# A change to a kernel

A Trainium2 kernel in raw Bass. Each change is traced through the code before it is run; then its result is given, and at the end why.

## The inputs

From the reference program:

~~~python
kernel_name = 'mk_adaln_d1_jaxref_r4_f00bca'
_drawn_inputs = setup_inputs
def setup_inputs(seed: int=0):
    np.random.seed(seed)
    _w = jnp.asarray
    def _L0_attn_setup():
        import jax, jax.numpy as jnp
        import numpy as np
        EPS = 1e-08
        def _combine(c1, c2):
            a1, b1 = c1
            a2, b2 = c2
            return (a1 * a2, a2 * b1 + b2)
        key = jax.random.key(seed)
        ks = jax.random.split(key, 5)
        B, S, D = (4, 512, 256)
        H = 2 * D
        x = jax.random.normal(ks[0], (B, S, D), dtype=jnp.float32)
        rms_scale = jnp.ones((D,), dtype=jnp.float32)
        split_scale = jax.random.uniform(ks[1], (D,), dtype=jnp.float32)
        W_K = jax.random.normal(ks[2], (D, H), dtype=jnp.float32) * D ** (-0.5)
        W_ugg = jax.random.normal(ks[3], (D, 3 * H), dtype=jnp.float32) * D ** (-0.5)
        W_out = jax.random.normal(ks[4], (H, D), dtype=jnp.float32) * H ** (-0.5)
        return {'x': x, 'rms_scale': rms_scale, 'split_scale': split_scale, 'W_K': W_K, 'W_ugg': W_ugg, 'W_out': W_out}
    _L0_attn_in = _L0_attn_setup()
    def _L0_ffn_setup():
        import jax, jax.numpy as jnp
        import numpy as np
        N_EMBED = 256
        FFN_HIDDEN = 1024
        NUM_EXPERTS = 8
        TOP_K = 2
        key = jax.random.key(seed)
        ks = jax.random.split(key, 8)
        d, f, E = (N_EMBED, FFN_HIDDEN, NUM_EXPERTS)
        s_d = 1.0 / np.sqrt(d)
        s_f = 1.0 / np.sqrt(f)
        return {'x': jax.random.normal(ks[0], (2, 512, d), dtype=jnp.float32), 'Wg': jax.random.uniform(ks[1], (d, E), jnp.float32, -s_d, s_d), 'bg': jax.random.uniform(ks[2], (E,), jnp.float32, -s_d, s_d), 'W1': jax.random.uniform(ks[3], (E, d, f), jnp.float32, -s_d, s_d), 'b1': jax.random.uniform(ks[4], (E, f), jnp.float32, -s_d, s_d), 'W2': jax.random.uniform(ks[5], (E, f, d), jnp.float32, -s_f, s_f), 'b2': jax.random.uniform(ks[6], (E, d), jnp.float32, -s_f, s_f)}
    _L0_ffn_in = _L0_ffn_setup()
    _L0_c = _w((lambda *s: np.random.randn(*s).astype(np.float32) * 0.05)(4, 256))
    _L0_wmod = _w((lambda *s: np.random.randn(*s).astype(np.float32) * 0.05)(256, 6 * 256) * 256 ** (-0.5))
    _d = {'L0_attn_x': _L0_attn_in['x'], 'L0_attn_rms_scale': _L0_attn_in['rms_scale'], 'L0_attn_split_scale': _L0_attn_in['split_scale'], 'L0_attn_W_K': _L0_attn_in['W_K'], 'L0_attn_W_ugg': _L0_attn_in['W_ugg'], 'L0_attn_W_out': _L0_attn_in['W_out'], 'L0_ffn_Wg': _L0_ffn_in['Wg'], 'L0_ffn_bg': _L0_ffn_in['bg'], 'L0_ffn_W1': _L0_ffn_in['W1'], 'L0_ffn_b1': _L0_ffn_in['b1'], 'L0_ffn_W2': _L0_ffn_in['W2'], 'L0_ffn_b2': _L0_ffn_in['b2'], 'L0_c': _L0_c, 'L0_wmod': _L0_wmod}
    _x0 = _d['L0_attn_x']
    _d['L0_attn_x'] = jax.random.normal(jax.random.fold_in(jax.random.key(seed), 1), (4, 1024, 256), dtype=_x0.dtype)
    del _x0
    return _d
def setup_inputs(seed=0):
    import zlib
    import numpy as np
    out = dict(_drawn_inputs(seed))
    spreads = {'L0_attn_rms_scale': (1.0, 0.6)}
    factors = {'L0_attn_split_scale': 4.433,
     'L0_attn_W_K': 8.0,
     'L0_ffn_bg': 8.0,
     'L0_ffn_b1': 25.42,
     'L0_ffn_b2': 8.0}
    for name, (base, spread) in spreads.items():
        noise = np.random.default_rng([zlib.crc32(name.encode()), seed]).standard_normal(out[name].shape)
        drawn = base * np.exp(spread * noise) if base else spread * noise
        out[name] = jnp.asarray(drawn.astype(out[name].dtype))
    for name, factor in factors.items():
        out[name] = (out[name] * factor).astype(out[name].dtype)
    return out
~~~

## The kernel

This version passes the check below. Parts that the changes do not touch are left out, as marked.

~~~python
from contextlib import ExitStack
import concourse.bass as bass
from concourse import mybir
F32 = mybir.dt.float32
F32R = mybir.dt.float32r
BF16 = mybir.dt.bfloat16
I32 = mybir.dt.int32
ALU = mybir.AluOpType
ACT = mybir.ActivationFunctionType
AX = mybir.AxisListType.X
D = 256
H = 512
# ... lines 13 to 20 left out
NB = 4
TOK = NG * T
CAP = TOK
MAGIC = 0x5F3759DF
NE0, NE = 5, 8
SPARE = E * CAP + E * 256
SENT = 16 * 8
# ... lines 28 to 37 stand in the diff
    "x2_summed", "x2_mean", "x2_squared", "x2_stats", "x2_scaled", "x2_scaled_last", "h2_ready", "h2_ready_last", "h2_turned", "h2t_copied", "logits_done",
    "chosen", "ranked", "ranks_read", "places_ready", "sent0", "sent4", "sent5", "sent6", "counted", "first_bound", "second_bound",
    "total_counted", "counts_ready", "gate_diff", "gate_sigmoid", "weights_ready", "pad_places", "pads_sent0",
    "pads_sent1", "few_ready", "pads_done", "meta_made", "meta_copied", "gb_loaded", "tick_pool", "tick_sp",
    "raw_loaded0", "raw_loaded1", "split_high1", "split_high2", "split_low1", "split_low2", "rows_loaded",
    "rows_turned", "rows_high", "rows_low", "layer1_done", "gelu_done", "hidden_low", "layer2_done", "y_taken",
    "y_ready", "y_sent0", "y_sent1", "dve_a", "dve_b", "dve_c", "dve_d", "act_own", "pool_own",
)
def build(nc, x, rms, split, W_K, W_ugg, W_out, Wg, bg, W1, b1, W2, b2, c, wmod, out):
# ... lines 47 to 53 left out
    with ExitStack() as ctx:
        def sb(stack, name, shape, dt=F32):
            return stack.enter_context(nc.sbuf_tensor(name, shape, dt))
# ... lines 57 to 60 left out
        ident = sb(ctx, "ident", [128, 128])
# ... lines 62 to 66 left out
        sv = sb(ctx, "sv", [128, 2])
# ... lines 68 to 78 left out
        rin = sb(ctx, "rin", [128, 2, 4])
# ... lines 80 to 109 left out
        tp = [ctx.enter_context(nc.psum_tensor(f"tp{i}", [128, 512], F32)) for i in range(2)]
        mm = [ctx.enter_context(nc.psum_tensor(f"mm{i}", [128, 512], F32)) for i in range(4)]
# ... lines 112 to 120 left out
        xb, hb = [None] * 3, [None] * 4
        xh, xl, wog = [None, None], [None, None], [None, None]
        SH, SL = [None, None], [None, None]
        with ExitStack() as gone:
            sqj = sb(gone, "sqj", [128, 4, D])
            wo = sb(gone, "wo", [128, 4, D])
            wog[0] = sb(gone, "wog0", [128, 4, D])
            xb[2] = sb(gone, "xb2", [128, 4, D])
            hb[0] = sb(gone, "hb0", [128, 4, D])
            hb[1] = sb(gone, "hb1", [128, 4, D])
            xb[0] = sb(gone, "xb0", [128, 4, D])
            xnb = sb(gone, "xnb", [128, 4, D])
            xh[0] = sb(gone, "xh0", [128, 2, T], F32R)
            xl[0] = sb(gone, "xl0", [128, 2, T], F32R)
# ... lines 135 to 140 left out
        with ExitStack() as mixing:
            WH = sb(mixing, "WH", [128, 2, 2048], F32R)
            WL = sb(mixing, "WL", [128, 2, 2048], F32R)
            xh[1] = sb(mixing, "xh1", [128, 2, T], F32R)
            xl[1] = sb(mixing, "xl1", [128, 2, T], F32R)
            xb[1] = sb(mixing, "xb1", [128, 4, D])
            hb[2] = sb(mixing, "hb2", [128, 4, D])
# ... lines 148 to 151 left out
            hb[3] = sb(mixing, "hb3", [128, 4, D])
# ... lines 153 to 169 left out
        wat = wraw[0].rearrange("p (c n) -> p c n", c=2)
# ... lines 171 to 177 left out
        rowsT = tp[0][:, :].rearrange("p (k t) -> p k t", k=2)
        dump = iof[:, 180:196].rearrange("p (j e) -> p j e", j=2)
        S = {name: ctx.enter_context(nc.semaphore("s_" + name)) for name in SEMAPHORES}
        own = {"dve_a": 0, "dve_b": 0, "dve_c": 0, "act_own": 0, "pool_own": 0}
# ... lines 182 to 184 left out
        def bc(ap, j):
            return ap.unsqueeze(1).to_broadcast([128, j, ap.shape[-1]])
        def link(e, ins, name):
            own[name] += 1
            ins.then_inc(S[name], 1)
            e.wait_ge(S[name], own[name])
        def lk(e, ins, name):
            own[name] += 1
            n = own[name]
            ins.then_inc(S[name], 1)
            yield
            e.wait_ge(S[name], n)
        def weave(*chains):
            live = list(chains)
            while live:
                for chain in list(live):
                    if next(chain, "done") == "done":
                        live.remove(chain)
        def some(n, *chains):
            for _ in range(n):
                for chain in chains:
# ... lines 206 to 213 stand in the diff
            return routing(g)[:, 0:4 * E]
        def at_places(g):
            return routing(g)[:, 128:128 + 4 * E]
        def at_base(g):
            return routing(g)[:, 160:160 + E]
        def at_totals():
            return tp[1][:, 256:256 + E]
        def early(i):
            return 0 if i < NE0 else 1
        def split_high(e, n, q):
            r = slice(q * 512, (q + 1) * 512)
# ... lines 225 to 229 left out
            else:
                e.activation(SH[n % 2][:, r], wraw[n % 2][:, r], ACT.Copy).then_inc(done, 1)
        def split_low(e, n, q):
            r = slice(q * 512, (q + 1) * 512)
            e.wait_ge(S["split_high1" if q < 4 else "split_high2"], 4 * n + q % 4 + 1)
            e.tensor_tensor(SL[n % 2][:, r], wraw[n % 2][:, r], SH[n % 2][:, r].bitcast(F32), ALU.subtract)\
# ... lines 236 to 244 left out
        def count_of(e, rs, n):
            k, half = (e.alloc_register(f"{name}{n}") for name in ("tiles", "half"))
            e.reg_alu(half, rs[n // (E // 2)], 5 * (n % (E // 2)), ALU.logical_shift_right)
            e.reg_alu(k, half, 1, ALU.logical_shift_right)
            e.reg_alu(k, k, 15, ALU.bitwise_and)
            e.reg_alu(half, half, 1, ALU.bitwise_and)
            return e.snap(k, min_val=1, max_val=CAP // TE - 1), half
        def more_tiles(e, rs, n, tile):
            k, half = count_of(e, rs, n)
            with e.Fori(0, k):
                tile(False, 2)
            with e.If_ne(half, 0):
# ... lines 257 to 287 left out
        def sp_program(e):
# ... lines 289 to 296 left out
            e.dma_start(xb[0][:, :, :], rows(x_rows, 0)).then_inc(S["x_loaded0"], 16)
            e.dma_start(vrow[0:64, :], b1.rearrange("e (f p) -> (e f) p", p=128)).then_inc(S["vec_loaded"], 16)
            e.dma_start(vrow[64:66, :], rms.rearrange("(c p) -> c p", p=128)).then_inc(S["vec_loaded"], 16)
            e.dma_start(vrow[66:68, :], split.rearrange("(c p) -> c p", p=128)).then_inc(S["vec_loaded"], 16)
            e.dma_start(vrow[68:76, :], c.rearrange("b (c p) -> (b c) p", p=128)).then_inc(S["vec_loaded"], 16)
            e.dma_start(wmod_sb[:, :, 0:512], wmod[:, 0:512].rearrange("(c p) n -> p c n", p=128))\
                .then_inc(S["wmod_loaded"], 16)
# ... lines 304 to 314 stand in the diff
            e.wait_ge(S["mod_written"], 16)
            e.dma_start(mb[:, 0, 2 * D:6 * D], modd[0, 2 * D:6 * D].partition_broadcast(128))\
                .then_inc(S["mod_loaded0"], 16)
            for b in range(1, 3):
                e.dma_start(mb[:, b, :], modd[b, :].partition_broadcast(128)).then_inc(S[f"mod_loaded{b}"], 16)
            e.wait_ge(S["zero_made"], 1)
            for n in range(E):
                e.dma_start(Xd[n * CAP:n * CAP + 128, :], zfill).then_inc(S["pads_zeroed"], 16)
            e.dma_start(Xd[SPARE:SPARE + 128, 0:D], zfill[:, 0:D]).then_inc(S["pads_zeroed"], 16)
            e.wait_ge(S["meta_made"], 4)
# ... lines 325 to 331 stand in the diff
                e.wait_ge(S["x2_ready"], g + 1)
                e.dma_start(rows(out_rows, g), x2b[:, g % 2, :, :]).then_inc(S[f"x2_stored{g % 2}"], 16)
            for g in range(NG):
                if g == 3:
                    e.wait_ge(S["h2_ready"], 2)
                    e.dma_start(mb[:, 0, :], modd[3, :].partition_broadcast(128)).then_inc(S["mod_loaded0"], 16)
                if g + 3 < NG:
# ... lines 339 to 376 left out
            e.wait_ge(S["main_done"], 16 * (NG - 1))
# ... lines 378 to 436 left out
        def pool_program(e):
            e.memset(ident[:, :], 0.0).then_inc(S["const_made"], 1)
# ... lines 439 to 442 left out
            e.affine_select(out=ident[:, :], in_=ident[:, :], compare_op=ALU.not_equal, fill=1.0, base=0,
# ... lines 444 to 469 left out
            e.wait_ge(S["vec_copied"], 1)
            e.tensor_tensor(sv[:, :], vT[:, 64:66], vT[:, 66:68], ALU.mult).then_inc(S["scale_made"], 1)
# ... lines 472 to 486 left out
            def ln1_modulate(g):
                b = g // 2
                if b == 0:
                    e.wait_ge(S["mod0_copied"], 2)
                else:
                    e.wait_ge(S[f"mod_loaded{b % 3}"], 16 * (b // 3 + 1))
                e.wait_ge(S["x_scaled"], g + 1)
                hg = hb[g % 4][:, :, :]
                link(e, e.tensor_tensor(hg, hg, bc(mod(b, 1), 4), ALU.mult), "pool_own")
                if g >= 2:
                    beside(g - 2, 2)
                e.tensor_tensor(hg, hg, bc(mod(b, 0), 4), ALU.add).then_inc(S["h_ready"], 1)
            def gate_wout(b):
                e.wait_ge(S["wout_loaded"], 16)
                e.wait_ge(S[f"mod_loaded{b % 3}"], 16 * (b // 3 + 1))
                past(e, "projected", 8 * (b - 1))
                e.tensor_tensor(wog[b % 2][:, :, :], wo[:, :, :], bc(mod(b, 2), 4), ALU.mult)\
                    .then_inc(S["wout_gated"], 1)
            def gate_h(g):
# ... lines 506 to 511 stand in the diff
                e.tensor_tensor(hg, hg, xb[g % 3][:, :, :], ALU.add).then_inc(S["hx_ready"], 1)
            def ln2_modulate(g):
                b = g // 2
                e.wait_ge(S["x2_scaled"], g + 1)
                hv = h2all[:, 4 * g:4 * g + 4, 0:D]
                link(e, e.tensor_tensor(hv, hv, bc(mod(b, 4), 4), ALU.mult), "pool_own")
                if g + 1 < NG - 1:
                    beside(g + 1, 3)
                e.tensor_tensor(hv, hv, bc(mod(b, 3), 4), ALU.add).then_inc(S["h2_ready"], 1)
            def ln2_modulate_half(half):
                g = NG - 1
                b = g // 2
                e.wait_ge(S["x2_scaled_last"], half + 1)
                for j in range(4 * g + 2 * half, 4 * g + 2 * half + 2):
                    hv = h2all[:, j, 0:D]
                    link(e, e.tensor_tensor(hv, hv, mod(b, 4), ALU.mult), "pool_own")
                    i = e.tensor_tensor(hv, hv, mod(b, 3), ALU.add)
                i.then_inc(S["h2_ready_last"], 1)
            def send(g, half):
                for n in range(4 * half, 4 * half + 4):
# ... lines 532 to 588 left out
            e.wait_ge(S["main_done"], 16 * (NG - 1))
# ... lines 590 to 642 left out
                    else:
                        grow("y_sent0", 16)
                if n:
                    tile(True, 2)
                more_tiles(e, ks, n, tile)
            due("gb_loaded", 32)
            due("y_sent0")
# ... lines 650 to 660 stand in the diff
            def ln1_scale(g):
                e.wait_ge(S["x_stats"], g + 1)
                past(e, "x2_ready", g - 3)
# ... lines 664 to 675 stand in the diff
                e.wait_ge(S["rms_ready"], g + 1)
                past(e, "xn_turned", 2 * g)
                for j in range(4):
                    i = e.activation(xnb[:, j, :], hb[g % 4][:, j, :], ACT.Copy, scale=rin[:, g % 2, j:j + 1])
                i.then_inc(S["xn_ready"], 1)
            def xn_high(g):
                for k in range(2):
                    e.wait_ge(S["xn_turned"], 2 * g + k + 1)
                    past(e, "main_done", 16 * (g - 1))
                    e.activation(xh[g % 2][:, k, :], tp[k][:, :], ACT.Copy).then_inc(S["xn_high"], 1)
            def gates_in(g, hc):
# ... lines 687 to 689 left out
                link(e, e.activation(kb[:, hc, 0:1], kb[:, hc, T:T + 1] if g % 2 else zcol[:, :], ACT.Copy), "act_own")
                e.wait_ge(S["main_done"], 4 * n + 1)
                e.activation(kb[:, hc, 1:T + 1], mm[0][:, :], ACT.Sigmoid).then_inc(S["k_ready"], 1)
                e.wait_ge(S["main_done"], 4 * n + 2)
                past(e, "u_gated", n - 1)
                e.activation(sgi[:, n % 2, :], mm[1][:, :], ACT.Sigmoid).then_inc(S["in_gated"], 1)
            def gate_out(g, hc):
                n = 4 * g + hc
                e.wait_ge(S["main_done"], 4 * n + 4)
                e.activation(mm[3][:, :], mm[3][:, :], ACT.Sigmoid).then_inc(S["out_gated"], 1)
# ... lines 700 to 707 left out
            def ln2_scale(g):
                e.wait_ge(S["x2_stats"], g + 1)
                e.wait_ge(S["pads_zeroed"], 16 * (E + 2))
                for j in range(4):
                    scale, bias = (rsn2[:, g % 2, q, j:j + 1] for q in range(2))
                    i = e.activation(h2all[:, 4 * g + j, 0:D], x2b[:, g % 2, j, :], ACT.Identity, scale=scale, bias=bias)
                i.then_inc(S["x2_scaled"], 1)
            def ln2_scale_half(half):
                g = NG - 1
                e.wait_ge(S["x2_stats"], NG)
                for j in range(2 * half, 2 * half + 2):
                    scale, bias = (rsn2[:, g % 2, q, j:j + 1] for q in range(2))
                    i = e.activation(h2all[:, 4 * g + j, 0:D], x2b[:, g % 2, j, :], ACT.Identity, scale=scale, bias=bias)
                i.then_inc(S["x2_scaled_last"], 1)
                if half:
                    e.sem_inc(S["x2_scaled"], 1)
            def h2t_copy(g):
                past(e, "logits_done", g)
                for k in range(2):
                    e.wait_ge(S["h2_turned"], 2 * g + k + 1)
                    e.activation(h2T[:, k, :], tp[k][:, :], ACT.Copy).then_inc(S["h2t_copied"], 1)
            def h2t_copy_half(g, half):
                past(e, "logits_done", g)
                e.wait_ge(S["h2_turned"], 2 * g + half + 1)
                e.activation(h2T[:, :, half * 256:(half + 1) * 256], tp[1][:, :].rearrange("p (k t) -> p k t", k=2), ACT.Copy)\
                    .then_inc(S["h2t_copied"], 1)
            def gate_sigmoid(g):
# ... lines 735 to 738 left out
                else:
                    e.activation(sgw[:, :, :], exw[:, :, :], ACT.Tanh, scale=0.5).then_inc(S["gate_sigmoid"], 1)
            def high_rows():
                due("rows_turned", 1)
                e.activation(fh[:, :, :], rowsT, ACT.Copy).then_inc(S["rows_high"], 1)
            e.wait_ge(S["const_made"], 4)
            e.activation(gl[:, :], zcol[:, :], ACT.Sigmoid)
            e.wait_ge(S["vec_turned"], 1)
            e.activation(vT[:, :], tp[0][:, 0:76], ACT.Copy).then_inc(S["vec_copied"], 1)
# ... lines 748 to 763 stand in the diff
                    h2t_copy(g - 2)
                gate_out(g, 0)
                if g == NG - 1:
                    e.wait_ge(S["projected"], 4 * (NG - 2))
                    e.wait_ge(S["hx_ready"], NG - 1)
                    for q in range(4, 8):
                        split_high(e, 0, q)
# ... lines 771 to 776 left out
                if g == 0:
                    ln1_square(1)
                elif g + 1 < NG:
                    ln1_xn(g + 1)
# ... lines 781 to 790 left out
                if g == 0:
                    ln1_xn(1)
# ... lines 793 to 796 left out
                if g + 1 < NG:
                    xn_high(g + 1)
# ... lines 799 to 801 left out
                if g + 2 < NG:
                    ln1_square(g + 2)
# ... lines 804 to 807 left out
            def gelu(n, f, parts):
                c_ = slice(0, 128 * parts)
# ... lines 810 to 812 left out
                e.activation(hh[:, f, c_], mm[f % 4][:, c_], ACT.Gelu_apprx_tanh, bias=bias)
                e.activation(mm[f % 4][:, c_], mm[f % 4][:, c_], ACT.Gelu_apprx_tanh, bias=bias)\
# ... lines 815 to 851 left out
            for n in range(E):
                def tile(first, parts):
                    for f in range(NF):
                        gelu(n, f, parts)
                        if first and n + 1 < E and f >= 4:
                            split_high(e, n + 1, f)
                    high_rows()
                if n:
                    tile(True, 2)
# ... lines 861 to 874 stand in the diff
                    for k in range(2):
                        for t, (a, b) in enumerate(((WH, xh), (WH, xl), (WL, xh))):
                            i = e.matmul(mm[q][:, :], a[:, k, c0:c0 + 128], b[g % 2][:, k, :],
                                         start=(k == 0 and t == 0), stop=(k == 1 and t == 2))
                    i.then_inc(S["main_done"], 1)
            def main(g, hc):
                main_part(g, hc, 0)
                main_part(g, hc, 1)
            def turn_xn(g):
                e.wait_ge(S["xn_ready"], g + 1)
                e.wait_ge(S["vec_copied"], 1)
                past(e, "xn_low", 2 * g)
                past(e, "ranks_read", g - 2)
                for k in range(2):
                    for j in range(4):
                        i = e.transpose(tp[k][:, j * 128:(j + 1) * 128], xnb[:, j, k * 128:(k + 1) * 128], ident[:, :])
                    i.then_inc(S["xn_turned"], 1)
            def project(g, hc):
# ... lines 893 to 897 left out
                for j in range(4):
                    i = e.matmul(yb[j // 2][:, (j % 2) * D:(j % 2 + 1) * D], og[:, n % 2, j * 128:(j + 1) * 128],
                                 wog[(g // 2) % 2][:, hc, :], start=(hc == 0 and j % 2 == 0), stop=(hc == 3),
                                 skip_group_check=True)
                i.then_inc(S["projected"], 1)
            def turn_h2(g):
                e.wait_ge(S["h2_ready"], g + 1)
                e.wait_ge(S["xn_low"], 2 * min(g + 3, NG))
                past(e, "ranks_read", g)
                for k in range(2):
                    for j in range(4):
                        i = e.transpose(tp[k][:, j * 128:(j + 1) * 128],
                                        h2all[:, 4 * g + j, k * 128:(k + 1) * 128], ident[:, :])
                    i.then_inc(S["h2_turned"], 1)
            def turn_h2_half(g, half):
                if g == NG - 1:
                    e.wait_ge(S["h2_ready_last"], half + 1)
# ... lines 915 to 917 left out
                e.wait_ge(S["h2t_copied"], 2 * g + half)
                for k in range(2):
                    for j in range(2):
                        i = e.transpose(tp[1][:, k * 256 + j * 128:k * 256 + (j + 1) * 128],
                                        h2all[:, 4 * g + 2 * half + j, k * 128:(k + 1) * 128], ident[:, :])
# ... lines 923 to 932 left out
            def rank(g):
# ... lines 934 to 938 left out
                e.matmul(o, upper[:, :], flat, start=True, stop=False, skip_group_check=True)
                for q in range(1, 4):
                    e.matmul(o[:, E * q:4 * E], ones[:, :], flat[:, 0:E * (4 - q)], start=False, stop=False,
                             skip_group_check=True)
                i = e.matmul(o, ones[:, :], bc(csum[:, :], 4), start=False, stop=True, skip_group_check=True)
                if g in (NG - 3, NG - 2):
                    i = e.matmul(at_base(g), ones[:, :], csum[:, :], start=True, stop=True, skip_group_check=True)
                if g == NG - 1:
                    for j in range(4):
                        e.matmul(at_totals(), ones[:, :], selb[:, j, :], start=(j == 0), stop=False, skip_group_check=True)
                    i = e.matmul(at_totals(), ones[:, :], csum[:, :], start=False, stop=True, skip_group_check=True)
                i.then_inc(S["ranked"], 1)
            def turn():
                due("rows_loaded", 32)
                for k in range(2):
                    for j in range(2):
                        i = e.transpose(rowsT[:, k, j * 128:(j + 1) * 128], xin[:, j, k * 128:(k + 1) * 128], ident[:, :])
                i.then_inc(S["rows_turned"], 1)
            def layer1(n, f):
# ... lines 958 to 960 left out
                for k in range(2):
                    for t, (a, b) in enumerate(((w1h, fh), (w1h, fl), (w1l, fh))):
                        i = e.matmul(mm[f % 4][:, 0:TE], a[:, k, f * 128:(f + 1) * 128], b[:, k, :],
                                     start=(k == 0 and t == 0), stop=(k == 1 and t == 2))
                i.then_inc(S["layer1_done"], 1)
            def layer2(n, f, parts):
# ... lines 967 to 969 left out
                for j in range(parts):
                    for t, (a, b) in enumerate(((hh, w2h), (hh, w2l), (hl, w2h))):
                        i = e.matmul(yb[0][:, j * D:(j + 1) * D], a[:, f, j * 128:(j + 1) * 128], b[:, f, :],
                                     start=(f == 0 and j == 0 and t == 0), stop=(f == NF - 1 and t == 2),
                                     skip_group_check=True)
# ... lines 975 to 977 left out
            e.transpose(tp[0][:, 0:76], vrow[:, :], ident[0:76, 0:76]).then_inc(S["vec_turned"], 1)
            e.wait_ge(S["c_silu"], 1)
            e.wait_ge(S["wmod_loaded"], 16)
            for to, c0 in ((mm[3], D), (yb[0], 0)):
                for k in range(2):
                    i = e.matmul(to[:, 0:D], scT[:, k, 0:1].to_broadcast([128, 128]), wmod_sb[:, k, c0:c0 + D],
                                 start=(k == 0), stop=(k == 1))
                i.then_inc(S["mod_made"], 1)
            for n in range(3):
                if n == 1:
                    e.wait_ge(S["wmod2_loaded"], 16)
                for k in range(2):
# ... lines 990 to 996 stand in the diff
                if g >= 2:
                    turn_h2(g - 2)
                main_part(g, 0, 1)
                if g >= 1:
                    project(g - 1, 3)
                if g >= 2:
                    logits(g - 2)
# ... lines 1004 to 1013 left out
                else:
                    turn_xn(g + 1)
# ... lines 1016 to 1022 left out
            for i in range(NE):
# ... lines 1024 to 1027 left out
                for f in range(NF):
                    if i == 0 and f < 4:
                        emptied, _ = KINDS[f]
# ... lines 1031 to 1080 left out
        def dve_program(e):
            due, grow, to_registers = counter(e, "dve", ("gelu_done", "rows_high", "layer2_done", "y_taken", "y_sent0", "y_sent1",
                                                         "rows_loaded", "gb_loaded", "dve_d"))
            def rsqrt(v, y, a):
                yield from lk(e, e.tensor_scalar(a.bitcast(I32), v.bitcast(I32), 1, None, ALU.logical_shift_right), "dve_a")
                yield from lk(e, e.tensor_scalar(y.bitcast(I32), a.bitcast(I32), -1, MAGIC, ALU.mult, ALU.add), "dve_a")
                for _ in range(3):
                    yield from lk(e, e.tensor_tensor(a, y, y, ALU.mult), "dve_a")
                    yield from lk(e, e.scalar_tensor_tensor(a, a, -0.5, v, ALU.mult, ALU.mult), "dve_a")
                    yield from lk(e, e.scalar_tensor_tensor(y, a, 1.5, y, ALU.add, ALU.mult), "dve_a")
            def moments(src, q, y, free, free_n, ready):
                for j in range(4):
                    i = e.bn_stats(bst[:, q, j, :], src[:, j, :])
                yield from lk(e, i, "dve_a")
                for j in range(4):
                    i = e.bn_aggr(mv[:, q, j, :], bst[:, q, j, :])
                yield from lk(e, i, "dve_a")
                v, a = nt[:, 2 * q, :], nt[:, 2 * q + 1, :]
                yield from lk(e, e.tensor_scalar(v, mv[:, q, :, 1], 1e-5, None, ALU.add), "dve_a")
# ... lines 1100 to 1103 left out
            def ln1_stats(g):
                e.wait_ge(S[X_LOADED[g % 3]], 16 * (g // 3 + 1))
                yield from moments(xb[g % 3][:, :, :], 0, rsn[:, g % 2, :, :], "x_scaled", g - 1, "x_stats")
            def ln1_norm(g):
                e.wait_ge(S["h_squared"], g + 1)
                v, y, a, d = (nt[:, q, :] for q in range(4, 8))
                yield from lk(e, e.tensor_scalar(v, ss[:, g % 2, :], 1.0 / D, 1e-34, ALU.mult, ALU.max), "dve_a")
                yield from rsqrt(v, y, a)
                yield from lk(e, e.tensor_tensor(d, v, y, ALU.mult), "dve_a")
# ... lines 1113 to 1123 stand in the diff
                    yield from lk(e, e.scalar_tensor_tensor(t, m, -1.0, m, ALU.mult, ALU.max), name)
                    yield from lk(e, e.tensor_scalar(m, m, 0.0, 2.0, ALU.is_ge, ALU.mult), name)
                    yield from lk(e, e.tensor_scalar(t, t, 0.25, None, ALU.max), name)
                    yield from lk(e, e.scalar_tensor_tensor(m, m, -1.0, t, ALU.add, ALU.mult), name)
                e.wait_ge(S["mod_copied"], 3)
                for n in (1, 4):
                    m = modr[:, n * D:(n + 1) * D]
                    e.tensor_scalar(m, m, 1.0, None, ALU.add)
                weave(guard(2, mtmp[:, 0, :], "dve_a"), guard(5, mtmp[:, 1, :], "dve_b"))
                e.sem_inc(S["mod_guarded"], 1)
            def xn_low(g):
                for k in range(2):
                    e.wait_ge(S["xn_high"], 2 * g + k + 1)
                    e.tensor_tensor(xl[g % 2][:, k, :], tp[k][:, :], xh[g % 2][:, k, :].bitcast(F32), ALU.subtract)\
                        .then_inc(S["xn_low"], 1)
            def low_rows():
                due("rows_high", 1)
                e.tensor_tensor(fl[:, :, :], rowsT, fh[:, :, :].bitcast(F32), ALU.subtract).then_inc(S["rows_low"], 1)
# ... lines 1142 to 1144 left out
            def recur(g, hc):
                n = 4 * g + hc
                e.wait_ge(S["in_gated"], n + 1)
                e.wait_ge(S["main_done"], 4 * n + 3)
                e.tensor_tensor(mm[2][:, :], mm[2][:, :], sgi[:, n % 2, :], ALU.mult).then_inc(S["u_gated"], 1)
                e.wait_ge(S["k_ready"], n + 1)
                e.wait_ge(S["u_gated"], n + 1)
                e.scalar_tensor_tensor(mm[2][:, :], kb[:, hc, 1:T + 1], 1.0, mm[2][:, :], ALU.subtract, ALU.mult)\
                    .then_inc(S["w_ready"], 1)
                e.wait_ge(S["w_ready"], n + 1)
                e.tensor_tensor_scan(ob[:, :], kb[:, hc, 0:T], mm[2][:, :], cy[:, hc:hc + 1] if g % 2 else 0.0,
# ... lines 1156 to 1159 left out
                e.tensor_tensor(og[:, n % 2, :], ob[:, :], mm[3][:, :], ALU.mult).then_inc(S["o_gated"], 1)
                if g % 2 == 0:
                    link(e, e.tensor_copy(cy[:, hc:hc + 1], ob[:, T - 1:T]), "dve_a")
            def add_y(g):
# ... lines 1164 to 1169 left out
                for j in range(4):
                    i = e.scalar_tensor_tensor(x2b[:, g % 2, j, :], hb[g % 4][:, j, :], 1.0,
                                               yb[j // 2][:, (j % 2) * D:(j % 2 + 1) * D], ALU.mult, ALU.subtract,
# ... lines 1173 to 1176 left out
            def ln2_stats(g):
# ... lines 1178 to 1180 left out
                yield from lk(e, e.tensor_scalar(v, sm2[:, 2, :], 1.0 / D, 1e-5, ALU.mult, ALU.add), "dve_a")
# ... lines 1182 to 1184 left out
            def top2(g):
# ... lines 1186 to 1195 left out
                yield from lk(e, e.tensor_tensor(Lg[:, :, :], at_logits(g).rearrange("p (j e) -> p j e", j=4),
                                                 bc(bgb[:, :], 4), ALU.add), "dve_b")
# ... lines 1198 to 1205 left out
                e.tensor_tensor(exw[:, :, 0:E], Lg[:, :, :], wide(m1), ALU.subtract)
                yield
                e.tensor_tensor(exw[:, :, E], m2, m1, ALU.subtract).then_inc(S["gate_diff"], 1)
# ... lines 1209 to 1263 left out
            def pads_go(n0, n1):
                t, x_, v = (prex[:, q, :, n0:n1] for q in range(1, 4))
                dmp = dump[:, :, n0:n1]
                link(e, e.tensor_tensor(t, x_, dmp, ALU.subtract), "dve_a")
                link(e, e.tensor_tensor(t, t, v, ALU.mult), "dve_a")
                link(e, e.tensor_tensor(t, t, dmp, ALU.add), "dve_a")
                e.tensor_scalar(prei[:, :, n0:n1], t, float(DW // MW), float(D // MW), ALU.mult, ALU.add)\
                    .then_inc(S["pad_places"], 1)
            def pads():
                x_, v = prex[:, 2, :, :], prex[:, 3, :, :]
                link(e, e.tensor_tensor(x_, rt[:, 2, 0:2, :], tq.unsqueeze(2).to_broadcast([128, 2, E]), ALU.subtract),
                     "dve_a")
                link(e, e.tensor_tensor(v, x_, ebase[:, 0:2, :], ALU.is_ge), "dve_a")
                link(e, e.scalar_tensor_tensor(v, selb[:, 0:2, :], 0.5, v, ALU.is_lt, ALU.mult), "dve_a")
                pads_go(0, 1)
            def pads_where():
                a, x_, v = (prex[:, q, :, :] for q in (0, 2, 3))
                link(e, e.tensor_tensor(a, ebase[:, 0:2, :], bc(nf[:, 0, :], 2), ALU.add), "dve_a")
                link(e, e.tensor_tensor(a, x_, a, ALU.is_ge), "dve_a")
                link(e, e.tensor_tensor(v, v, a, ALU.mult), "dve_a")
                pads_go(1, E)
            def counts():
                yield from lk(e, e.tensor_scalar(nf[:, 1, :], nf[:, 0, :], -128.0, None, ALU.add), "dve_a")
                e.tensor_scalar(nmint[:, :], nf[:, 1, :], 0.0, None, ALU.max).then_inc(S["counts_ready"], 1)
                yield
                yield from lk(e, e.tensor_reduce(kf3[:, 2:3], nf[:, 1, :], AX, ALU.min), "dve_a")
                e.tensor_scalar(few[:, :], kf3[:, 2:3], 0.0, None, ALU.is_lt).then_inc(S["few_ready"], 1)
                yield
            def tile_counts():
                e.tensor_scalar(less[:, 0:1], bounds[:, 5:6], float(TE), None, ALU.subtract)
                yield
                yield from lk(e, e.tensor_scalar(less[:, 1:2], bounds[:, 9:10], float(CAP), None, ALU.subtract), "dve_a")
                yield from lk(e, e.tensor_tensor(nf[:, :, 0:2], nf[:, :, 0:2], bc(less[:, :], 2), ALU.subtract), "dve_a")
                yield from lk(e, e.tensor_tensor(ncmp[:, :, :, :], nf[:, :, :].unsqueeze(3).to_broadcast([128, 2, E, 14]),
                                                 thr.unsqueeze(1).to_broadcast([128, 2, E, 14]), ALU.is_gt), "dve_a")
                yield from lk(e, e.tensor_reduce(kf2[:, :, :], ncmp[:, :, :, :], AX, ALU.add), "dve_a")
                yield from lk(e, e.scalar_tensor_tensor(kf2[:, 0, :], kf2[:, 0, :], 2.0, kf2[:, 1, :], ALU.add, ALU.add), "dve_a")
                yield from lk(e, e.tensor_tensor(kf2[:, 0, :], kf2[:, 0, :], iof[:, 196:204], ALU.mult), "dve_a")
                yield from lk(e, e.tensor_reduce(kf3[:, 0:2], kf2[:, 0, :].rearrange("p (h i) -> p h i", h=2), AX, ALU.add), "dve_a")
                e.tensor_copy(kpk[:, :], kf3[:, 0:2]).then_inc(S["counts_ready"], 1)
                yield
# ... lines 1305 to 1322 stand in the diff
                    weave(ln1_stats(1))
                elif g + 2 < NG:
                    weave(ln1_stats(g + 2), ln1_norm(g + 1))
                elif g + 1 < NG:
                    weave(ln1_norm(g + 1))
                else:
                    e.wait_ge(S["x2_ready"], NG - 2)
# ... lines 1330 to 1343 left out
                if g + 1 < NG:
                    xn_low(g + 1)
                else:
                    e.wait_ge(S["xn_turned"], 2 * NG)
# ... lines 1348 to 1356 left out
            def hidden(f, parts):
                w_ = slice(0, 128 * parts)
                due("gelu_done", 1)
                e.tensor_tensor(hl[:, f, w_], mm[f % 4][:, w_], hh[:, f, w_].bitcast(F32), ALU.subtract)\
# ... lines 1361 to 1376 left out
            def result(b2row, parts, fresh):
                due("layer2_done", NF)
                e.tensor_tensor(ytmp[:, 0:parts, :], yb[0][:, 0:parts * D].rearrange("p (j d) -> p j d", j=parts),
                                bc(b2row, parts), ALU.add).then_inc(S["y_taken"], 1)
# ... lines 1381 to 1392 left out
            e.wait_ge(S["main_done"], 16 * NG)
# ... lines 1394 to 1397 left out
            for i in range(NE):
# ... lines 1399 to 1402 left out
                for f in range(NF):
# ... lines 1404 to 1408 left out
                    if i == 0 and f in (3, 4):
                        some(3, choice)
                    if i == 0 and f >= 5:
                        some(2, choice, spread)
                    if i == 1 and f == 0:
                        weave(spread)
                    if i == 1 and f >= 2:
                        some(2, places)
                        some(1, shares)
# ... lines 1418 to 1421 left out
                    if i == 2 and f >= 3:
                        some(3, second)
                    if i == 3 and f in range(1, 7):
                        some(2, last_places)
                        some(1, last_shares)
# ... lines 1427 to 1432 left out
                    if i == 5 and f < 5:
                        some(2, loops)
# ... lines 1435 to 1440 left out
                if i == 0:
                    weave(choice)
                    some(4, spread)
# ... lines 1444 to 1504 left out
~~~

## The check

Each version is built for the chip and then run in the instruction-level simulator with its race detector on. The run must end, and the outputs must be finite and agree with the reference within bounds. A version can fail by a data race, a semaphore race, a deadlock, NaN or inf, wrong values, a read of memory that it has not written, or a refusal by the build. The simulator fills memory that was never written with NaN and refuses most reads of bytes that still belong to an earlier tile.

## Change 1, to the kernel above

~~~diff
--- before.py
+++ after.py
@@ -28,10 +28,11 @@
 KINDS = (("k_ready", 0), ("in_gated", 2), ("scanned", 1), ("o_gated", 3))
 X_LOADED = ("x_loaded0", "x_loaded1", "x_loaded2")
 SEMAPHORES = (
-    "x_loaded0", "x_loaded1", "x_loaded2", "wk_loaded", "wugg_loaded", "wout_loaded", "wmod_loaded", "wmod2_loaded",
+    "x_loaded0", "x_loaded1", "x_loaded2", "wk_loaded", "wugg_loaded1", "wugg_loaded2", "wugg_loaded3", "wout_loaded", "wmod_loaded", "wmod2_loaded",
     "vec_loaded", "gate_loaded", "b2_loaded0", "b2_loaded1", "const_made", "iota_made", "vec_turned", "vec_copied", "c_sigmoid",
     "c_silu", "scale_made", "mod_made", "mod0_copied", "mod_copied", "mod_guarded", "mod_written", "mod_loaded0",
     "mod_loaded1", "mod_loaded2", "zero_made", "pads_zeroed", "w_high", "w_low", "wout_gated",
+    "x_first_scaled", "h_first", "xn_first_ready", "xn_first_turned", "xn_first_high", "xn_first_low",
     "x_stats", "x_scaled", "h_ready", "h_squared", "rms_ready", "xn_ready", "xn_turned", "xn_high", "xn_low",
     "hx_ready", "main_done", "in_gated", "k_ready", "out_gated", "u_gated", "w_ready", "scanned",
     "o_gated", "projected", "x2_ready", "x2_stored0", "x2_stored1",
@@ -206,8 +207,10 @@
                     next(chain, None)
         def mod(b, n):
             return mb[:, b % 3, n * D:(n + 1) * D]
-        def kinds_of(part):
-            return slice(0, H) if part == 0 else slice(H, 4 * H)
+        def kind_of(q):
+            return slice(KINDS[q][1] * H, (KINDS[q][1] + 1) * H)
+        def by_half(half):
+            return tp[half][:, :].rearrange("p (k t) -> p k t", k=2)
         def routing(g):
             return tp[0 if g < NG - 2 else 1]
         def at_logits(g):
@@ -304,11 +307,14 @@
             e.dma_start(wat[:, :, 0:H], W_K.rearrange("(c p) n -> p c n", p=128)).then_inc(S["wk_loaded"], 16)
             e.dma_start(wmod_sb[:, :, 512:1536], wmod[:, 512:1536].rearrange("(c p) n -> p c n", p=128))\
                 .then_inc(S["wmod2_loaded"], 16)
-            e.dma_start(wat[:, :, H:4 * H], W_ugg.rearrange("(c p) n -> p c n", p=128)).then_inc(S["wugg_loaded"], 16)
-            e.dma_start(wo[:, :, :], W_out.rearrange("(c p) n -> p c n", p=128)).then_inc(S["wout_loaded"], 16)
+            for q in range(1, 4):
+                c0 = (KINDS[q][1] - 1) * H
+                e.dma_start(wat[:, :, kind_of(q)], W_ugg[:, c0:c0 + H].rearrange("(c p) n -> p c n", p=128))\
+                    .then_inc(S[f"wugg_loaded{q}"], 16)
             e.dma_start(wg[:, :, :], Wg.rearrange("(c p) n -> p c n", p=128)).then_inc(S["gate_loaded"], 16)
             e.dma_start(bgb[:, :], bg.partition_broadcast(128)).then_inc(S["gate_loaded"], 16)
             e.dma_start(xb[1][:, :, :], rows(x_rows, 1)).then_inc(S["x_loaded1"], 16)
+            e.dma_start(wo[:, :, :], W_out.rearrange("(c p) n -> p c n", p=128)).then_inc(S["wout_loaded"], 16)
             e.dma_start(xb[2][:, :, :], rows(x_rows, 2)).then_inc(S["x_loaded2"], 16)
             e.wait_ge(S["mod_guarded"], 1)
             e.dma_start(modd, modr).then_inc(S["mod_written"], 16)
@@ -325,7 +331,7 @@
             e.dma_start(Xd[SPARE:SPARE + 128, D:DW], prem[:, 0, :]).then_inc(S["pads_zeroed"], 16)
             e.dma_start(b2e[:, :], b2[0:1, :].rearrange("e d -> (e d)").partition_broadcast(128))\
                 .then_inc(S["b2_loaded0"], 16)
-            e.wait_ge(S["w_low"], 4)
+            e.wait_ge(S["w_low"], 8)
             load_w1(0)
             load_w2(0)
             def store_x2(g):
@@ -506,6 +512,8 @@
                 b = g // 2
                 e.wait_ge(S[f"mod_loaded{b % 3}"], 16 * (b // 3 + 1))
                 e.wait_ge(S["xn_ready"], g + 1)
+                if g == 0:
+                    e.wait_ge(S["xn_first_ready"], 1)
                 e.wait_ge(S[X_LOADED[g % 3]], 16 * (g // 3 + 1))
                 hg = hb[g % 4][:, :, :]
                 link(e, e.tensor_tensor(hg, hg, bc(mod(b, 2), 4), ALU.mult), "pool_own")
@@ -650,11 +658,12 @@
             due("y_sent1")
         def act_program(e):
             due, grow, to_registers = counter(e, "act", ("layer1_done", "layer2_done", "rows_turned"))
-            def weights_high(part, k):
-                cols = kinds_of(part)
-                e.wait_ge(S[("wk_loaded", "wugg_loaded")[part]], 16)
+            def weights_high(q):
+                cols = kind_of(q)
+                e.wait_ge(S[f"wugg_loaded{q}" if q else "wk_loaded"], 16)
                 e.wait_ge(S["scale_made"], 1)
-                e.activation(WH[:, k, cols], wat[:, k, cols], ACT.Copy, scale=sv[:, k:k + 1]).then_inc(S["w_high"], 1)
+                for k in range(2):
+                    e.activation(WH[:, k, cols], wat[:, k, cols], ACT.Copy, scale=sv[:, k:k + 1]).then_inc(S["w_high"], 1)
             def mod_rows(n):
                 e.wait_ge(S["mod_made"], n + 3)
                 e.activation(modr[:, n * 512:(n + 1) * 512], mm[n][0:NB, :], ACT.Copy).then_inc(S["mod_copied"], 1)
@@ -664,12 +673,16 @@
                 for j in range(4):
                     i = e.activation(hb[g % 4][:, j, :], xb[g % 3][:, j, :], ACT.Identity,
                                      scale=rsn[:, g % 2, 0, j:j + 1], bias=rsn[:, g % 2, 1, j:j + 1])
+                    if g == 0 and j == 1:
+                        i.then_inc(S["x_first_scaled"], 1)
                 i.then_inc(S["x_scaled"], 1)
             def ln1_square(g):
-                e.wait_ge(S["h_ready"], g + 1)
+                e.wait_ge(*((S["h_ready"], g + 1) if g else (S["h_first"], 1)))
                 past(e, "rms_ready", g - 1)
                 past(e, "h_squared", g)
                 for j in range(4):
+                    if g == 0 and j == 2:
+                        e.wait_ge(S["h_ready"], 1)
                     i = e.activation(sqj[:, j, :], hb[g % 4][:, j, :], ACT.Square, accum_out=ss[:, g % 2, j:j + 1])
                 i.then_inc(S["h_squared"], 1)
             def ln1_xn(g):
@@ -748,16 +761,22 @@
             e.wait_ge(S["vec_copied"], 1)
             e.activation(sgc[:, :], vT[:, 68:76], ACT.Sigmoid).then_inc(S["c_sigmoid"], 1)
             ln1_scale(0)
-            weights_high(0, 0)
-            weights_high(0, 1)
+            weights_high(0)
+            ln1_square(0)
             mod_rows(0)
-            ln1_square(0)
-            weights_high(1, 0)
-            weights_high(1, 1)
-            ln1_xn(0)
+            weights_high(1)
             mod_rows(1)
             mod_rows(2)
-            xn_high(0)
+            e.wait_ge(S["rms_ready"], 1)
+            for j in range(2):
+                i = e.activation(xnb[:, j, :], hb[0][:, j, :], ACT.Copy, scale=rin[:, 0, j:j + 1])
+            i.then_inc(S["xn_first_ready"], 1)
+            weights_high(2)
+            e.wait_ge(S["xn_first_turned"], 1)
+            e.activation(xh[0][:, :, 0:256], by_half(0), ACT.Copy).then_inc(S["xn_first_high"], 1)
+            e.wait_ge(S["xn_turned"], 2)
+            e.activation(xh[0][:, :, 256:512], by_half(1), ACT.Copy).then_inc(S["xn_high"], 2)
+            weights_high(3)
             for g in range(NG):
                 gates_in(g, 0)
                 if g >= 2:
@@ -861,14 +880,36 @@
                 more_tiles(e, ks, n, tile)
         def pe_program(e):
             due, grow, to_registers = counter(e, "pe", ("hidden_low", "y_taken", "rows_loaded", "rows_low"))
+            def main_first():
+                c0 = KINDS[0][1] * H
+                e.wait_ge(S["w_low"], 2)
+                e.wait_ge(S["mod_copied"], 1)
+                for half in range(2):
+                    if half:
+                        e.wait_ge(S["xn_low"], 2)
+                    else:
+                        e.wait_ge(S["xn_first_low"], 1)
+                    t_ = slice(half * 256, (half + 1) * 256)
+                    for k in range(2):
+                        for t, (a, b) in enumerate(((WH, xh), (WH, xl), (WL, xh))):
+                            i = e.matmul(mm[0][:, t_], a[:, k, c0:c0 + 128], b[0][:, k, t_],
+                                         start=(half == 0 and k == 0 and t == 0), stop=(k == 1 and t == 2),
+                                         skip_group_check=True)
+                i.then_inc(S["main_done"], 1)
             def main_part(g, hc, part):
                 n = 4 * g + hc
-                e.wait_ge(S["xn_low"], 2 * g + 2)
-                e.wait_ge(S["w_low"], 4)
-                if n == 0:
-                    e.wait_ge(S["mod_copied"], 3)
-                    e.wait_ge(S["mod0_copied"], 2)
+                if n:
+                    e.wait_ge(S["xn_low"], 2 * g + 2)
                 for q in range(2 * part, 2 * part + 2):
+                    if n == 0 and q == 0:
+                        main_first()
+                        continue
+                    if n == 0:
+                        e.wait_ge(S["w_low"], 2 * q + 2)
+                        if q < 3:
+                            e.wait_ge(S["mod_copied"], q + 1)
+                        else:
+                            e.wait_ge(S["mod0_copied"], 2)
                     emptied, kind = KINDS[q]
                     past(e, emptied, n)
                     c0 = kind * H + hc * 128
@@ -990,7 +1031,19 @@
                     i = e.matmul(mm[n][0:NB, :], scT[:, k, :], wmod_sb[:, k, n * 512:(n + 1) * 512],
                                  start=(k == 0), stop=(k == 1))
                 i.then_inc(S["mod_made"], 1)
-            turn_xn(0)
+            e.wait_ge(S["xn_first_ready"], 1)
+            e.wait_ge(S["vec_copied"], 1)
+            for half in range(2):
+                if half:
+                    e.wait_ge(S["xn_ready"], 1)
+                for k in range(2):
+                    for j in range(2):
+                        i = e.transpose(by_half(half)[:, k, j * 128:(j + 1) * 128],
+                                        xnb[:, 2 * half + j, k * 128:(k + 1) * 128], ident[:, :])
+                if half:
+                    i.then_inc(S["xn_turned"], 2)
+                else:
+                    i.then_inc(S["xn_first_turned"], 1)
             for g in range(NG):
                 last = g == NG - 1
                 main_part(g, 0, 0)
@@ -1113,11 +1166,16 @@
                 yield from lk(e, e.tensor_scalar(d, d, 1e-8, None, ALU.add), "dve_a")
                 past(e, "xn_ready", g - 1)
                 e.reciprocal(rin[:, g % 2, :], d).then_inc(S["rms_ready"], 1)
-            def weights_low(part, k):
-                cols = kinds_of(part)
-                e.wait_ge(S["w_high"], 2 * part + k + 1)
-                e.scalar_tensor_tensor(WL[:, k, cols], wat[:, k, cols], sv[:, k:k + 1], WH[:, k, cols].bitcast(F32),
-                                       ALU.mult, ALU.subtract).then_inc(S["w_low"], 1)
+            def weights_low(q):
+                cols = kind_of(q)
+                for k in range(2):
+                    e.wait_ge(S["w_high"], 2 * q + k + 1)
+                    e.scalar_tensor_tensor(WL[:, k, cols], wat[:, k, cols], sv[:, k:k + 1], WH[:, k, cols].bitcast(F32),
+                                           ALU.mult, ALU.subtract).then_inc(S["w_low"], 1)
+            def first_scale(half):
+                h_ = hb[0][:, 2 * half:2 * half + 2, :]
+                yield from lk(e, e.tensor_tensor(h_, h_, bc(mod(0, 1), 2), ALU.mult), "dve_a")
+                e.tensor_tensor(h_, h_, bc(mod(0, 0), 2), ALU.add).then_inc(S["h_ready" if half else "h_first"], 1)
             def mod_guards():
                 def guard(n, t, name):
                     m = modr[:, n * D:(n + 1) * D]
@@ -1305,18 +1363,32 @@
             weave(ln1_stats(0))
             e.wait_ge(S["mod_made"], 1)
             e.tensor_scalar(mb[:, 0, D:2 * D], mm[3][:, 0:D], 1.0, None, ALU.add).then_inc(S["mod0_copied"], 1)
+            e.wait_ge(S["mod0_copied"], 1)
+            e.wait_ge(S["x_first_scaled"], 1)
+            halves = [first_scale(half) for half in range(2)]
+            some(1, halves[0])
+            e.wait_ge(S["x_scaled"], 1)
+            some(1, halves[1])
             e.wait_ge(S["mod_made"], 2)
             e.tensor_copy(mb[:, 0, 0:D], yb[0][:, 0:D]).then_inc(S["mod0_copied"], 1)
             e.wait_ge(S["mod0_copied"], 2)
-            e.wait_ge(S["x_scaled"], 1)
-            link(e, e.tensor_tensor(hb[0][:, :, :], hb[0][:, :, :], bc(mod(0, 1), 4), ALU.mult), "dve_a")
-            e.tensor_tensor(hb[0][:, :, :], hb[0][:, :, :], bc(mod(0, 0), 4), ALU.add).then_inc(S["h_ready"], 1)
-            weights_low(0, 0)
-            weights_low(0, 1)
+            some(1, halves[0])
+            some(1, halves[1])
+            weights_low(0)
             weave(ln1_norm(0))
-            weights_low(1, 0)
-            weights_low(1, 1)
-            xn_low(0)
+            e.wait_ge(S["rms_ready"], 1)
+            for j in range(2, 4):
+                i = e.tensor_scalar(xnb[:, j, :], hb[0][:, j, :], rin[:, 0, j:j + 1], None, ALU.mult)
+            i.then_inc(S["xn_ready"], 1)
+            weights_low(1)
+            e.wait_ge(S["xn_first_high"], 1)
+            e.tensor_tensor(xl[0][:, :, 0:256], by_half(0), xh[0][:, :, 0:256].bitcast(F32), ALU.subtract)\
+                .then_inc(S["xn_first_low"], 1)
+            e.wait_ge(S["xn_high"], 2)
+            e.tensor_tensor(xl[0][:, :, 256:512], by_half(1), xh[0][:, :, 256:512].bitcast(F32), ALU.subtract)\
+                .then_inc(S["xn_low"], 2)
+            weights_low(2)
+            weights_low(3)
             for g in range(NG):
                 if g == 0:
                     mod_guards()
~~~

### Trace

1. The hunks in order.
   - SEMAPHORES: `wugg_loaded` becomes `wugg_loaded1..3`; six "first" names are added (`x_first_scaled`, `h_first`, `xn_first_ready/turned/high/low`).
   - Helpers: `kinds_of` becomes `kind_of(q)`, and `by_half(half)` views tp[half] as [128,2,256].
   - SP: W_ugg is loaded in three DMAs, `wo` moves after xb[1], and the `w_low` wait goes from 4 to 8.
   - Pool `gate_h`: extra wait on `xn_first_ready`.
   - ACT: `weights_high(q)`, `ln1_scale`, `ln1_square` and a new prologue.
   - PE: `main_first`, waits in `main_part`, and half-wise transposes for group 0.
   - DVE: `weights_low(q)`, `first_scale` and a new prologue that writes half of xnb.

2. Weight columns. KINDS gives kinds 0, 2, 1, 3 for q = 0..3. For q=1, `c0 = (2-1)*512 = 512`, so W_ugg columns 512:1024 go to wat columns 1024:1536. The old single DMA put W_ugg column j at wat column 512+j, which agrees. q=2 gives 0:512 into 512:1024, and q=3 gives 1024:1536 into 1536:2048. The matmul's `kind * H + hc * 128` reads the same layout.

3. Weight counts. ACT increments `w_high` twice per q, for a total of 8. DVE waits 2q+k+1 and increments `w_low` to 8. The PE waits for n == 0 are 2 (`main_first`), 4, 6 and 8. SP waits 8 before `load_w1(0)` overwrites wraw[0], of which wat is a view; all ACT and DVE reads of wat lie behind that count. Later hc tiles carry no `w_low` wait, but PE has already passed 8 in `main_part(0, 0, 1)`.

4. First scaling. ACT `ln1_scale(0)` increments `x_first_scaled` at j=1 and `x_scaled` at j=3. Does DVE touch rows still being written? Half 0 covers j 0,1 and is multiplied after `x_first_scaled`; half 1 follows the `x_scaled` wait. The first `some(1, halves[0])` runs to the yield in `lk`: the multiply takes dve_a value n. halves[1] takes n+1. The second pair of `some` calls waits n and adds, then waits n+1 and adds. mod(0,1) is behind `mod0_copied` 1 and mod(0,0) behind 2. h_first gets 1 and `h_ready` gets 1. The generators end there, and `next(chain, None)` absorbs the end.

5. Squares and norm. ACT reads j 0,1 after `h_first` and j 2,3 after `h_ready` 1, then increments `h_squared`. DVE `ln1_norm(0)` waits on that and increments `rms_ready`. ACT and DVE both wait `rms_ready` 1 before reading rin: ACT writes xnb rows 0,1 and DVE rows 2,3, which are disjoint. DVE's read of its own hb result is ordered through `h_ready`, ACT and `h_squared`.

6. Is `xn_ready`, now raised by DVE for group 0, still enough for its users? `gate_h(0)` overwrites hb[0] in place; ACT's reads of rows 0,1 are covered by the added `xn_first_ready` wait. `ln1_norm(2)` overwrites rin[:,0] after `past(e, "xn_ready", 1)`, which no longer covers ACT's read of rin. But DVE earlier waited `xn_first_high`, which ACT increments after its xnb activations; the Trainium skill's PSUM page says ScalarE's queue is strict FIFO, so those reads are finished. `ln1_xn(1)` reuses xnb after `xn_turned` 2, raised by PE's last transpose; the skill's TensorE page says matmuls complete in program order. ACT's own `xn_ready` increment for group 1 follows its wait on `xn_turned` 2, so it cannot stand in for DVE's.

7. Transposes. Half 0 fills all 512 columns of tp[0], half 1 those of tp[1]. `xnb[:, 2*half+j, k*128...]` lands at k, j*128, and xh columns 0:256 or 256:512 receive it, so the token order is kept. tp[0] previously held the vector transpose, and PE waits `vec_copied`. Do two engines meet in a bank? ACT reads tp[0] after `xn_first_turned`; DVE reads tp[0] after `xn_first_high`; meanwhile ACT reads tp[1] after `xn_turned` 2, and PE writes only tp[1] during the tp[0] phase. DVE reads tp[1] after `xn_high` 2. The banks differ wherever the work overlaps. `turn_xn(1)` waits `xn_low` 2, and PE has passed `xn_first_low` too.

8. Accumulation in `main_first`. start is true only for half 0, k 0, t 0. It clears the bits of mm[0] over all four quadrants, since M is 128, including what the modulation matmul left on partitions 0:4. Half 1's first matmul lacks start, finds columns 256:512 clear and overwrites; its next five add. The skill's PSUM page allows this for disjoint columns of one bank, and says the last flag has no effect on hardware, so half 0's stop is harmless there. `i.then_inc` raises `main_done` to 1.

9. Modulation banks. mm[0], mm[1], mm[2] are read by `mod_rows(0..2)`, which raise `mod_copied` in order; PE waits q+1 for each before overwriting. mm[3] and yb[0] are read by DVE, and `mod0_copied` 2 precedes q=3 and any `project`. The narrowed waits still cover each bank.

10. Could the prologue deadlock?
    - ACT: `weights_high(0)`, square (needs DVE adds), `mod_rows(0)`, `weights_high(1)`, `mod_rows(1)` and `mod_rows(2)`, `rms_ready`, xnb, `weights_high(2)`, tp[0], tp[1], `weights_high(3)`.
    - DVE: adds (need `mod_made` 2), `weights_low(0)` (needs `w_high` 2), norm, xnb, `weights_low(1)` (needs 4), the two xl halves, `weights_low(2)` and `weights_low(3)`.
    - PE: modulation, half 0, half 1 (needs `xn_ready`, which precedes `weights_low(1)`), then the main tile.

    ACT's wait on `xn_turned` 2 comes before `weights_high(3)`, and DVE reaches `xn_ready` without `w_high` above 2. SP issues the loads before its `mod_guarded` wait. No cycle appears.

11. `xn_turned`, `xn_high` and `xn_low` are raised by 2 in one compute instruction. Totals stay 2, so group 1's waits on 3 and 4 hold. The skill's constraint list says compute semaphores go by 1; whether a builder enforces that is not shown, and the printed kernel gives no other example. This is a residual risk. The rest is legal: xnb's `tensor_scalar` takes a [128,1] fp32 scalar, and there are no new tensors. Eight more semaphores on a list of roughly 130 stay under the 256 on the core, of which some are reserved.

12. Weighing: no ordering gap, wrong index or cycle was found. The riskiest new access is the later overwrite of rin[:,0], closed by DVE's `e.wait_ge(S["xn_first_high"], 1)`. The increments of 2 remain as a small build doubt. The forecast is a pass.

Verdict before the run: it passes the check (chance of passing: 86 in 100).

### Result

The version passed the check. It also gave the right result on a Trainium2 chip.

## Why change 1 passed

A near version failed with a data race:

~~~text
PsumBankConflict: PSUM bank conflict (core 0): Activation READ(tp0) and the earlier PE WRITE(tp0) both use PSUM bank 0, partitions 0-31, and nothing orders them: the earlier instruction is PE instruction #17 and engine Activation is only synchronized with PE instructions through #15.
Prior Instruction I-5199 :  PE Matmult out=[dt.float32@tp0_set+384:[[512, 128], [1, 128]]] in=[dt.float32@ident_set:[[128, 128], [1, 128]], dt.float32@xnb_set+768:[[1024, 128], [1, 128]]] start_tensor_calc=True stop_tensor_calc=True is_transpose=True tile_size=(128, 128) tile_position=(0, 0)  update:S[s_xn_turned]++1
[cut]
~~~

From that version to this one:

~~~diff
--- before.py
+++ after.py
@@ -210,4 +210,6 @@
         def kind_of(q):
             return slice(KINDS[q][1] * H, (KINDS[q][1] + 1) * H)
+        def by_half(half):
+            return tp[half][:, :].rearrange("p (k t) -> p k t", k=2)
         def routing(g):
             return tp[0 if g < NG - 2 else 1]
@@ -772,10 +774,7 @@
             weights_high(2)
             e.wait_ge(S["xn_first_turned"], 1)
-            for k in range(2):
-                i = e.activation(xh[0][:, k, 0:256], tp[k][:, 0:256], ACT.Copy)
-            i.then_inc(S["xn_first_high"], 1)
-            for k in range(2):
-                e.wait_ge(S["xn_turned"], k + 1)
-                e.activation(xh[0][:, k, 256:512], tp[k][:, 256:512], ACT.Copy).then_inc(S["xn_high"], 1)
+            e.activation(xh[0][:, :, 0:256], by_half(0), ACT.Copy).then_inc(S["xn_first_high"], 1)
+            e.wait_ge(S["xn_turned"], 2)
+            e.activation(xh[0][:, :, 256:512], by_half(1), ACT.Copy).then_inc(S["xn_high"], 2)
             weights_high(3)
             for g in range(NG):
@@ -1035,13 +1034,15 @@
             e.wait_ge(S["xn_first_ready"], 1)
             e.wait_ge(S["vec_copied"], 1)
-            for k in range(2):
-                for j in range(2):
-                    i = e.transpose(tp[k][:, j * 128:(j + 1) * 128], xnb[:, j, k * 128:(k + 1) * 128], ident[:, :])
-            i.then_inc(S["xn_first_turned"], 1)
-            e.wait_ge(S["xn_ready"], 1)
-            for k in range(2):
-                for j in range(2, 4):
-                    i = e.transpose(tp[k][:, j * 128:(j + 1) * 128], xnb[:, j, k * 128:(k + 1) * 128], ident[:, :])
-                i.then_inc(S["xn_turned"], 1)
+            for half in range(2):
+                if half:
+                    e.wait_ge(S["xn_ready"], 1)
+                for k in range(2):
+                    for j in range(2):
+                        i = e.transpose(by_half(half)[:, k, j * 128:(j + 1) * 128],
+                                        xnb[:, 2 * half + j, k * 128:(k + 1) * 128], ident[:, :])
+                if half:
+                    i.then_inc(S["xn_turned"], 2)
+                else:
+                    i.then_inc(S["xn_first_turned"], 1)
             for g in range(NG):
                 last = g == NG - 1
@@ -1382,11 +1383,9 @@
             weights_low(1)
             e.wait_ge(S["xn_first_high"], 1)
-            for k in range(2):
-                i = e.tensor_tensor(xl[0][:, k, 0:256], tp[k][:, 0:256], xh[0][:, k, 0:256].bitcast(F32), ALU.subtract)
-            i.then_inc(S["xn_first_low"], 1)
-            for k in range(2):
-                e.wait_ge(S["xn_high"], k + 1)
-                e.tensor_tensor(xl[0][:, k, 256:512], tp[k][:, 256:512], xh[0][:, k, 256:512].bitcast(F32), ALU.subtract)\
-                    .then_inc(S["xn_low"], 1)
+            e.tensor_tensor(xl[0][:, :, 0:256], by_half(0), xh[0][:, :, 0:256].bitcast(F32), ALU.subtract)\
+                .then_inc(S["xn_first_low"], 1)
+            e.wait_ge(S["xn_high"], 2)
+            e.tensor_tensor(xl[0][:, :, 256:512], by_half(1), xh[0][:, :, 256:512].bitcast(F32), ALU.subtract)\
+                .then_inc(S["xn_low"], 2)
             weights_low(2)
             weights_low(3)
~~~

The place most easily broken is the split of group 0's transposes, where PE writes the second half while ACT and DVE still read the first. The deciding rule is on the skill's PSUM page and in the message: two engines may not use one bank and quadrant at once, even at disjoint columns.

`by_half(half)` gives each half its own bank. Half 0 fills `tp[0]` and half 1 fills `tp[1]`, so PE, released by `xn_ready`, writes only `tp[1]` while ACT's `by_half(0)` copy and DVE's subtraction read `tp[0]`. The later reads of `tp[1]` follow `e.wait_ge(S["xn_turned"], 2)` and `e.wait_ge(S["xn_high"], 2)`.

The near version put both halves of each `k` in one bank: ACT read `tp[k][:, 0:256]` after `xn_first_turned`, while PE went on to `tp[k][:, 256:512]`. The message names a PE write at `tp0_set+384` from `xnb_set+768`, which is k 0, j 3. ACT was synchronized only through #15, consistent with the last first-half transpose, and the write was #17. The columns were disjoint, but the bank was the same.

In the kernel before the change, one `turn_xn(0)` filled each bank and raised `xn_turned` for it before `xn_high(0)` read it.

The trace in hindsight. The forecast was right. Step 7 decided it: half 0 fills `tp[0]`, half 1 fills `tp[1]`, and PE writes only `tp[1]` while `tp[0]` is read, exactly what the near version lacked.

Step 11 is false in "on a list of roughly 130": the list had 115 names before the change and 123 after it.

The increment by 2, left open in step 11, is settled: the build, the simulator and the chip accepted it, although the Trainium skill's constraint list says compute semaphores go by 1.

Step 3 rested on the left-out body of `load_w1`, and step 6 on the left-out definition of `past`.

To carry over. When a PSUM handoff is split so that consumers start on the first part while TensorE writes the rest, check that the parts lie in different banks (or quadrants); disjoint columns of one bank do not separate the engines.
